# Pacing the Pool queue's indirect gathers and late scatters by the attention unit counter, and reordering the Pool loop around them

A Trainium2 kernel in raw Bass, reviewed for correctness before it was run.

## The reference

~~~python
import numpy as np
import jax
import jax.numpy as jnp
def _softmax(x, axis=-1):
    return jax.nn.softmax(x, axis=axis)
def _gelu(x):
    return jax.nn.gelu(x, approximate=True)
def _silu(x):
    return jax.nn.silu(x)
def _sigmoid(x):
    return jax.nn.sigmoid(x)
def _layernorm(x, axis=-1, eps=1e-05):
    m = jnp.mean(x, axis=axis, keepdims=True)
    v = jnp.var(x, axis=axis, keepdims=True)
    return (x - m) / jnp.sqrt(v + eps)
def _scatter_add(tgt, idx, src, axis=0):
    return tgt.at[idx].add(src)
def _segment_sum(src, seg, n):
    return jax.ops.segment_sum(src, seg, n)
kernel_name = 'mk_hybrid_d1_jaxref_r8_972ff3'
def setup_inputs(seed: int=0):
    np.random.seed(seed)
    _w = jnp.asarray
    def _L0_attn_a_setup():
        import jax, jax.numpy as jnp
        import numpy as np
        INV_SQRT2 = 0.7071067811865476
        def _haar_wavedec(x, level):
            details = []
            a = x
            for _ in range(level):
                e, o = (a[:, :, 0::2, :], a[:, :, 1::2, :])
                details.append((e - o) * INV_SQRT2)
                a = (e + o) * INV_SQRT2
            return [a] + details[::-1]
        def _haar_idwt_step(a, d):
            e = (a + d) * INV_SQRT2
            o = (a - d) * INV_SQRT2
            B, H, Lh, Dh = a.shape
            return jnp.stack([e, o], axis=3).reshape(B, H, 2 * Lh, Dh)
        key = jax.random.key(seed)
        ks = jax.random.split(key, 6)
        B, L, D, H, M = (8, 512, 128, 16, 3)
        Dh = D // H
        return {'query': jax.random.normal(ks[0], (B, L, D), jnp.float32), 'W_qkv': jax.random.normal(ks[1], (3 * D, D), jnp.float32) * 0.02, 'b_qkv': jnp.zeros((3 * D,), jnp.float32), 'W_out': jax.random.normal(ks[2], (D, D), jnp.float32) * 0.02, 'b_out': jnp.zeros((D,), jnp.float32), 'weight_q': jax.random.normal(ks[3], (H, M, Dh), jnp.float32), 'weight_v': jax.random.normal(ks[4], (H, M, Dh), jnp.float32)}
    _L0_attn_a_in = _L0_attn_a_setup()
    def _L0_attn_b_setup():
        import jax, jax.numpy as jnp
        import numpy as np
        D_MODEL = 128
        N_HEADS = 16
        WINDOW = 128
        TOPK_RATIO = 0.25
        N_GLOBAL = 64
        B, N = (2, 256)
        key = jax.random.key(seed)
        ks = jax.random.split(key, 8)
        s = 0.02
        return {'x': jax.random.normal(ks[0], (B, N, D_MODEL), jnp.float32), 'Wq': jax.random.normal(ks[1], (D_MODEL, D_MODEL), jnp.float32) * s, 'bq': jnp.zeros((D_MODEL,), jnp.float32), 'Wk': jax.random.normal(ks[2], (D_MODEL, D_MODEL), jnp.float32) * s, 'bk': jnp.zeros((D_MODEL,), jnp.float32), 'Wv': jax.random.normal(ks[3], (D_MODEL, D_MODEL), jnp.float32) * s, 'bv': jnp.zeros((D_MODEL,), jnp.float32), 'Wo': jax.random.normal(ks[4], (D_MODEL, D_MODEL), jnp.float32) * s, 'bo': jnp.zeros((D_MODEL,), jnp.float32), 'Ws': jax.random.normal(ks[5], (N_HEADS, D_MODEL), jnp.float32) * s, 'bs': jnp.zeros((N_HEADS,), jnp.float32)}
    _L0_attn_b_in = _L0_attn_b_setup()
    def _L0_ffn_setup():
        import jax, jax.numpy as jnp
        import numpy as np
        TOP_K = 2
        key = jax.random.key(seed)
        kx, kg, k1, k2 = jax.random.split(key, 4)
        B, T, D, E, H = (4, 128, 128, 8, 256)
        x = jax.random.normal(kx, (B, T, D), dtype=jnp.float32)
        Wg = jax.random.normal(kg, (D, E), dtype=jnp.float32) * 0.02
        W1 = jax.random.normal(k1, (E, D, H), dtype=jnp.float32) * 0.02
        W2 = jax.random.normal(k2, (E, H, D), dtype=jnp.float32) * 0.02
        return {'x': x, 'Wg': Wg, 'W1': W1, 'W2': W2}
    _L0_ffn_in = _L0_ffn_setup()
    _d = {'L0_attn_a_query': _L0_attn_a_in['query'], 'L0_attn_a_W_qkv': _L0_attn_a_in['W_qkv'], 'L0_attn_a_b_qkv': _L0_attn_a_in['b_qkv'], 'L0_attn_a_W_out': _L0_attn_a_in['W_out'], 'L0_attn_a_b_out': _L0_attn_a_in['b_out'], 'L0_attn_a_weight_q': _L0_attn_a_in['weight_q'], 'L0_attn_a_weight_v': _L0_attn_a_in['weight_v'], 'L0_attn_b_Wq': _L0_attn_b_in['Wq'], 'L0_attn_b_bq': _L0_attn_b_in['bq'], 'L0_attn_b_Wk': _L0_attn_b_in['Wk'], 'L0_attn_b_bk': _L0_attn_b_in['bk'], 'L0_attn_b_Wv': _L0_attn_b_in['Wv'], 'L0_attn_b_bv': _L0_attn_b_in['bv'], 'L0_attn_b_Wo': _L0_attn_b_in['Wo'], 'L0_attn_b_bo': _L0_attn_b_in['bo'], 'L0_attn_b_Ws': _L0_attn_b_in['Ws'], 'L0_attn_b_bs': _L0_attn_b_in['bs'], 'L0_ffn_Wg': _L0_ffn_in['Wg'], 'L0_ffn_W1': _L0_ffn_in['W1'], 'L0_ffn_W2': _L0_ffn_in['W2']}
    _x0 = _d['L0_attn_a_query']
    _d['L0_attn_a_query'] = jax.random.normal(jax.random.fold_in(jax.random.key(seed), 1), (4, 512, 128), dtype=_x0.dtype)
    del _x0
    return _d
def reference(L0_attn_a_query, L0_attn_a_W_qkv, L0_attn_a_b_qkv, L0_attn_a_W_out, L0_attn_a_b_out, L0_attn_a_weight_q, L0_attn_a_weight_v, L0_attn_b_Wq, L0_attn_b_bq, L0_attn_b_Wk, L0_attn_b_bk, L0_attn_b_Wv, L0_attn_b_bv, L0_attn_b_Wo, L0_attn_b_bo, L0_attn_b_Ws, L0_attn_b_bs, L0_ffn_Wg, L0_ffn_W1, L0_ffn_W2):
    def _L0_attn_a_ref(query, W_qkv, b_qkv, W_out, b_out, weight_q, weight_v):
        import jax, jax.numpy as jnp
        import numpy as np
        INV_SQRT2 = 0.7071067811865476
        def _haar_wavedec(x, level):
            details = []
            a = x
            for _ in range(level):
                e, o = (a[:, :, 0::2, :], a[:, :, 1::2, :])
                details.append((e - o) * INV_SQRT2)
                a = (e + o) * INV_SQRT2
            return [a] + details[::-1]
        def _haar_idwt_step(a, d):
            e = (a + d) * INV_SQRT2
            o = (a - d) * INV_SQRT2
            B, H, Lh, Dh = a.shape
            return jnp.stack([e, o], axis=3).reshape(B, H, 2 * Lh, Dh)
        B, L, D = query.shape
        H, M, Dh = weight_q.shape
        qkv = query @ W_qkv.T + b_qkv
        q = qkv[..., :D].reshape(B, L, H, Dh).transpose(0, 2, 1, 3)
        v = qkv[..., 2 * D:].reshape(B, L, H, Dh).transpose(0, 2, 1, 3)
        cq = _haar_wavedec(q, M)
        cv = _haar_wavedec(v, M)
        prod = []
        for j in range(M):
            wq = weight_q[None, :, j, None, :]
            wv = weight_v[None, :, j, None, :]
            prod.append(cq[j] * wq * (cv[j] * wv))
        prod.append(cq[M] * cv[M])
        a = prod[0]
        for d in prod[1:]:
            a = _haar_idwt_step(a, d)
        out = a.transpose(0, 2, 1, 3).reshape(B, L, D)
        return out @ W_out.T + b_out
    def _L0_attn_b_ref(x, Wq, bq, Wk, bk, Wv, bv, Wo, bo, Ws, bs):
        import jax, jax.numpy as jnp
        import numpy as np
        D_MODEL = 128
        N_HEADS = 16
        WINDOW = 128
        TOPK_RATIO = 0.25
        N_GLOBAL = 64
        B, N = (2, 256)
        Bx, Nx, C = x.shape
        H, D = (N_HEADS, C // N_HEADS)
        scale = 1.0 / jnp.sqrt(jnp.asarray(D, x.dtype))
        def heads(t):
            return t.reshape(Bx, Nx, H, D).transpose(0, 2, 1, 3)
        q = heads(x @ Wq.T + bq)
        k = heads(x @ Wk.T + bk)
        v = heads(x @ Wv.T + bv)
        attn = jnp.einsum('bhnd,bhmd->bhnm', q, k) * scale
        idx = jnp.arange(Nx)
        band = jnp.abs(idx[:, None] - idx[None, :]) <= WINDOW
        attn = jnp.where(band[None, None], attn, -jnp.inf)
        local_out = jnp.einsum('bhnm,bhmd->bhnd', jax.nn.softmax(attn, axis=-1), v)
        k_tokens = max(int(Nx * TOPK_RATIO), 1)
        scores = (x @ Ws.T + bs).transpose(0, 2, 1)
        top_idx = jax.lax.top_k(scores, k_tokens)[1]
        gather = lambda t: jnp.take_along_axis(t, top_idx[..., None], axis=2)
        k_t, v_t = (gather(k), gather(v))
        attn_t = jnp.einsum('bhnd,bhkd->bhnk', q, k_t) * scale
        topk_out = jnp.einsum('bhnk,bhkd->bhnd', jax.nn.softmax(attn_t, axis=-1), v_t)
        k_g, v_g = (k[:, :, :N_GLOBAL], v[:, :, :N_GLOBAL])
        attn_g = jnp.einsum('bhnd,bhgd->bhng', q, k_g) * scale
        global_out = jnp.einsum('bhng,bhgd->bhnd', jax.nn.softmax(attn_g, axis=-1), v_g)
        out = (local_out + topk_out + global_out) / 3.0
        out = out.transpose(0, 2, 1, 3).reshape(Bx, Nx, C)
        return out @ Wo.T + bo
    def _L0_ffn_ref(x, Wg, W1, W2):
        import jax, jax.numpy as jnp
        import numpy as np
        TOP_K = 2
        B, T, D = x.shape
        E = W1.shape[0]
        logits = jnp.einsum('btd,de->bte', x, Wg)
        probs = jax.nn.softmax(logits, axis=-1)
        top_w, top_i = jax.lax.top_k(probs, TOP_K)
        top_w = top_w / (jnp.sum(top_w, axis=-1, keepdims=True) + 1e-08)
        N = B * T
        oh = jax.nn.one_hot(top_i.reshape(N, TOP_K), E, dtype=x.dtype)
        combine = jnp.sum(oh * top_w.reshape(N, TOP_K)[..., None], axis=1)
        xt = x.reshape(N, D)
        h = jnp.einsum('td,edh->teh', xt, W1)
        h = jnp.square(jax.nn.relu(h))
        y = jnp.einsum('teh,ehd->ted', h, W2)
        out = jnp.einsum('te,ted->td', combine, y)
        return out.reshape(B, T, D)
    x = L0_attn_a_query
    x = x + _L0_attn_a_ref(_layernorm(x, axis=-1), L0_attn_a_W_qkv, L0_attn_a_b_qkv, L0_attn_a_W_out, L0_attn_a_b_out, L0_attn_a_weight_q, L0_attn_a_weight_v)
    x = x + _L0_ffn_ref(_layernorm(x, axis=-1), L0_ffn_Wg, L0_ffn_W1, L0_ffn_W2)
    x = x + _L0_attn_b_ref(_layernorm(x, axis=-1), L0_attn_b_Wq, L0_attn_b_bq, L0_attn_b_Wk, L0_attn_b_bk, L0_attn_b_Wv, L0_attn_b_bv, L0_attn_b_Wo, L0_attn_b_bo, L0_attn_b_Ws, L0_attn_b_bs)
    x = x + _L0_ffn_ref(_layernorm(x, axis=-1), L0_ffn_Wg, L0_ffn_W1, L0_ffn_W2)
    return x
_drawn_inputs = setup_inputs
def setup_inputs(seed=0):
    import zlib
    import numpy as np
    out = dict(_drawn_inputs(seed))
    spreads = {'L0_attn_a_b_qkv': (0.0, 0.436),
     'L0_attn_a_b_out': (0.0, 0.427),
     'L0_attn_b_bq': (0.0, 2.0),
     'L0_attn_b_bk': (0.0, 2.0),
     'L0_attn_b_bv': (0.0, 1.777),
     'L0_attn_b_bo': (0.0, 0.403),
     'L0_attn_b_bs': (0.0, 0.1)}
    factors = {'L0_attn_a_W_qkv': 3.551,
     'L0_attn_a_weight_q': 4.004,
     'L0_attn_a_weight_v': 3.992,
     'L0_attn_b_Wq': 23.223,
     'L0_attn_b_Wk': 24.367,
     'L0_attn_b_Wv': 8.0,
     'L0_attn_b_Ws': 64.0,
     'L0_ffn_Wg': 8.0,
     'L0_ffn_W1': 8.0,
     'L0_ffn_W2': 8.0}
    for name, (base, spread) in spreads.items():
        noise = np.random.default_rng([zlib.crc32(name.encode()), seed]).standard_normal(out[name].shape)
        drawn = base * np.exp(spread * noise) if base else spread * noise
        out[name] = jnp.asarray(drawn.astype(out[name].dtype))
    for name, factor in factors.items():
        out[name] = (out[name] * factor).astype(out[name].dtype)
    return out
~~~

## The kernel before

This version passed the check below.

Parts that the change does not touch are left out, as marked.

~~~python
from contextlib import ExitStack
import concourse.bass as bass
from concourse import mybir
F32 = mybir.dt.float32
F16 = mybir.dt.float16
BF16 = mybir.dt.bfloat16
ALU = mybir.AluOpType
ACT = mybir.ActivationFunctionType
AX_X = mybir.AxisListType.X
P = 128
B, L, D = 4, 512, 128
T = L // P
H, DH = 16, 8
GROUPS, HG = 4, 4
E, HID = 8, 256
HALVES = HID // P
N_GLOBAL = 64
K_TOP = L // 4
ROUNDS = K_TOP // 8
PICKS = 3 * ROUNDS - 1
REST = 16 * (11 + P // H)
LH = L // 2
SLOT = 32
K_W = SLOT // 2
KV_W = K_W + DH
LN_EPS = 1e-5
SCALE = float(1.0 / (DH ** 0.5))
KW = L + N_GLOBAL + K_TOP
KG0, KS0 = L, L + N_GLOBAL
PAIR_KEYS, TOP_KEYS = slice(L, L + 2 * N_GLOBAL), slice(L + 2 * N_GLOBAL, L + 2 * N_GLOBAL + K_TOP)
SPREADS = HG + HG // 2
TAKEN = -3.0e38
OFF = -1.0e30
SHIFT = 24
LOCAL, GLOBAL, TOP = range(3)
BANDS = [(0, 16, 0), (16, 32, 1), (32, 64, 2), (64, 128, None)]
GPAIR = 2
UNITS_Q = HG * (T + 1) + HG // GPAIR
GLOBAL_W, TOP_W = HG * T, HG * T + HG // GPAIR
UNITS = HG * T + HG + HG // 2
ROWS = T + 2
LEAD = 8
FIRST_LEAD = 4
PT_RING = 8
SCORE_RING = 3
PART = DH + 1
NG = B * GROUPS
# ... lines 48 to 58 left out
def q_order():
    local = [divmod(w, T) for w in range(GLOBAL_W)]
    order = {w: (GPAIR * n, T + 1) for n, w in enumerate((2, 5))} | {w: (i, T) for i, w in enumerate((8, 11, 14, 17))}
    return [order[w] if w in order else local.pop(0) for w in range(UNITS_Q)]
def q_unit(g, w):
# ... lines 64 to 70 left out
Q_ORDER = q_order()
def scored(u):
    if u < UNITS:
        return UNITS_Q + FIRST_LEAD + (u + 1) * (UNITS_Q + LEAD - FIRST_LEAD) // UNITS
    return min(NG * UNITS_Q, UNITS_Q + LEAD + (u + 1) * UNITS_Q // UNITS)
def scored_beside(g, u):
    return range(scored(g * UNITS + u - 1), scored(g * UNITS + u))
def row_unit(u):
    return min(u // HG, T + 1), u - HG * min(u // HG, T + 1)
def row_of(unit):
    g, u = divmod(unit, UNITS)
    return g * ROWS + min(u // HG, T + 1)
NORM_AT, KV_AT, AGAIN_AT = 9, 13, 20
KV_ONE = 2
PAIR = 2
ROWS_SEL = PAIR * SLOT
MORE_ROUNDS = {(g, u) for g in range(1, 5) for u in range(0, UNITS, 2)} | {(5, u) for u in (0, 2, 4)}
A_PERIOD = 3
LANE_BEFORE = {2: 0, 3: 2}
GATE_SPREAD = ((0, 1, 2, 3, 4, 5),)
IN_RING, Y_RING = 8, 4
READ = 4
ROW_W = D + 16
UNUSED = 4096
# ... lines 95 to 105 left out
EARLY = Wave("early", 2, 2)
LATE = Wave("late", 0, 3)
PAIRS = EARLY.first * E
NT_EARLY, NT = EARLY.nt, LATE.nt
WAVE = LATE.count
DENSE = (B - WAVE) * E
GATE_ONE = {1: (0, 1), 2: (2, 3), 3: (4, 5)}
ROUTE_PAIR, SLOTS_PAIR = {7: 2, 10: 3}, {7: 2, 10: 3}
TABLE_PAIR = {11: (0, 1), 12: (2,)}
C_PAIR = 8
ZERO_PAIR = {2: (1, 0), 3: (1, 1), 4: (1, 2), 5: (1, 3), 6: (0, 0), 7: (0, 1), 8: (0, 2), 9: (0, 3)}
C_TILE, SCORES_TILE, QKV_TILE, QK_TILE, VALUE_TILE = 2, 3, 7, {5: 0, 6: 1}, 4
ROUNDS_TILE = {i: 2 if i < 12 else 3 for i in range(4, NT_EARLY - 1)}
ROWS_TILE, STORE_TILE = 7, 12
C_AT = {(0, 11): ("turn", 2), (0, 16): ("turn", 3), (0, 18): ("score",),
        (1, 6): ("qkv", 2, 0), (1, 17): ("qkv", 2, 1), (2, 6): ("qkv", 2, 2), (2, 17): ("qkv", 2, 3),
        (3, 6): ("qkv", 3, 0), (3, 17): ("qkv", 3, 1), (4, 6): ("qkv", 3, 2), (6, 7): ("qkv", 3, 3)}
NORMS_C = {(0, 4): 2, (0, 7): 3}
BIAS_C = {3: 2, 7: 3}
TILES_AHEAD = (3, 2, 3, 3)
TILES_BESIDE = (5, 5, 5, 5, 0, 0, 0, 0)
SUM_AT = {6: (0, 1), 7: (2,)}
GATE_PARTS = 6
TAILS = {(4, 16): (0, 0), (5, 16): (0, 1), (6, 16): (0, 2), (7, 16): (0, 3),
         (8, 16): (1, 0), (9, 16): (1, 1), (10, 16): (1, 2), (11, 16): (1, 3),
         (12, 16): (2, 0), (12, 18): (2, 1), (13, 7): (2, 2), (13, 16): (2, 3)}
NORMS = {(6, 6): 0, (10, 6): 1, (13, 5): 2}
EXPS = {(7, 18): 0, (11, 18): 1, (13, 18): 2}
GATES = {(7, 19): (0, 0), (7, 21): (0, 1), (8, 1): (0, 2), (8, 3): (0, 3), (8, 5): (0, 4), (8, 6): (0, 5),
         (11, 19): (1, 0), (11, 21): (1, 1), (12, 1): (1, 2), (12, 3): (1, 3), (12, 5): (1, 4), (12, 6): (1, 5),
         (13, 19): (2, 0), (13, 21): (2, 1), (14, 1): (2, 2), (14, 3): (2, 3), (14, 5): (2, 4), (14, 6): (2, 5)}
ROUTES = {(8, 7): 0, (12, 7): 1, (14, 6): 2}
SLOTS_AT = {(8, 8): 0, (12, 8): 1, (14, 7): 2}
TABLE_STEPS = {(14, 11): 0, (14, 14): 1, (14, 17): 2}
SCATTERS = {9: (0, range(0, 4)), 10: (0, range(4, 8)), 13: (1, range(0, 8)), 14: (2, range(0, 8))}
SEL_GROUP, SEL_AT = 5, 7
def a_steps(n):
    if n < 2:
        yield 5 + n, 1
    for a in range(2, B):
        step = n + 1 - A_PERIOD * (a - 2)
        if (a, step) != (2, 0) and 0 <= step < 7:
            yield step, a
def shared_bank_uses():
    order = [("qk", 0), ("qk", 1), ("kv", 0), ("again", 0)]
    for g in range(NG):
        at = {NORM_AT: ("norm", g - 1)} if g else {KV_ONE: ("kv", 1)}
        if g + 2 < NG:
            at[qk_at(g)], at[KV_AT] = ("qk", g + 2), ("kv", g + 2)
        if g + 1 < NG:
            at[AGAIN_AT] = ("again", g + 1)
        if g == SEL_GROUP:
            at[SEL_AT] = ("sel",)
        for u in range(UNITS):
            if (g, u) in TAILS:
                at[u] = ("tail", *TAILS[g, u])
            if (g, u) in ROUTES:
                at[u] = ("route", ROUTES[g, u])
            if (g, u) in C_AT:
                at[u] = C_AT[g, u]
        order += [at[u] for u in sorted(at)]
    order += [("norm", NG - 1)] + [("tail", B - 1, k) for k in range(4)]
    uses = {}
    for u in order:
# ... lines 170 to 182 left out
def build(nc, x, w_qv, w_out, haar, haar_inv, chan, rows, w_gate, w1, w2, w_qkv, w_s, w_o,
          ident, band_q, band_k, tri, iota, tie, kshift, out):
    ctx = ExitStack()
    with ctx:
        def sb(name, shape, dt=F32):
            return ctx.enter_context(nc.sbuf_tensor(name, shape, dt))
        def sem(name):
            return ctx.enter_context(nc.semaphore(name))
        WQV = sb("WQV", [P, 2 * D])
        WOUT = sb("WOUT", [P, D])
        HAAR = sb("HAAR", [P, P])
        HINV = sb("HINV", [P, P])
        CHAN = sb("CHAN", [P, 10])
        BS = sb("BS", [P, 2])
        PLACE = sb("PLACE", [P, B * H])
        ROW = sb("ROW", [P, 5 * D])
        WG = sb("WG", [P, E])
# ... lines 200 to 202 left out
        WQKV = sb("WQKV", [P, 3 * D])
        WS = sb("WS", [P, SLOT + H])
        WO = sb("WO", [P, D])
        IDENT = sb("IDENT", [P, P])
        BANDQ = sb("BANDQ", [P, 3 * P])
        BANDK = sb("BANDK", [P, 2, P], BF16)
        POS = sb("POS", [P, T, P])
# ... lines 210 to 212 left out
        IDB = sb("IDB", [P, P], BF16)
        IDH = sb("IDH", [P, P], F16)
        TRI = sb("TRI", [P, 2, P], BF16)
        IOTA = sb("IOTA", [P, P], BF16)
        TIE = sb("TIE", [P, E, E])
        KSH = sb("KSH", [P, 3])
        WPROD = sb("WPROD", [P, 3])
        BQV = sb("BQV", [P, 2])
        HALF = sb("HALF", [P, T])
        ZERO = sb("ZERO", [P, 1])
        MEAN_C = sb("MEAN_C", [P, 2, T])
        X = sb("X", [P, B * T, D])
        XNT_ALL = sb("XNT_ALL", [P, B * L])
        COMB = sb("COMB", [P, B * T, E])
        QKV = sb("QKV", [P, B * T, 3 * D])
        VG = sb("VG", [P, B, D])
        STAT = {n: sb(f"STAT_{n}", [P, T, 6]) for n in "agctAG"}
        MV = {n: sb(f"MV_{n}", [P, T, 2]) for n in "agctAG"}
        VE = {n: sb(f"VE_{n}", [P, T]) for n in "agctAG"}
        RSTD = {n: sb(f"RSTD_{n}", [P, T]) for n in "agctAG"}
        XN = {n: sb(f"XN_{n}", [P, T, D]) for n in "agct"}
        XB = [sb(f"XB{n}", [P, T, D]) for n in range(2)]
        HXT = sb("HXT", [P, L])
        QS = sb("QS", [P, L])
        VS = sb("VS", [P, L])
        PR = sb("PR", [P, L])
        CS = sb("CS", [P, L])
        GM = sb("GM", [P, T])
        GL = sb("GL", [P, T, E])
        GE = sb("GE", [P, T, E])
        GP = sb("GP", [P, T, E])
        GT = sb("GT", [P, T, E, E])
        GQ = sb("GQ", [P, T, E, E])
        GR = sb("GR", [P, T, E])
        SC = sb("SC", [P, LH])
        SW = sb("SW", [P, LH])
        BEST = sb("BEST", [P, 2, K_TOP])
        FOUND = sb("FOUND", [P, K_TOP], mybir.dt.uint32)
        TSEB = sb("TSEB", [P, 2, K_TOP])
        HALF_B = sb("HALF_B", [P, 2, PAIR, H])
        FIRST_HALF = sb("FIRST_HALF", [P, PAIR, H])
        TOKEN = sb("TOKEN", [P, PAIR, H])
        CHOSEN = sb("CHOSEN", [P, B * H], mybir.dt.uint32)
        QST = [sb(f"QST{n}", [P, T, H, SLOT], F16) for n in range(2)]
        KST = [sb(f"KST{n}", [P, T, H, SLOT], F16) for n in range(2)]
        V32 = [sb(f"V32{n}", [P, T, H, SLOT]) for n in range(2)]
        KV = sb("KV", [P, T, H, KV_W])
        GOT = [sb(f"GOT{n}", [P, HG, KV_W]) for n in range(2)]
        GOT_K = [sb(f"GOT_K{n}", [P, HG, K_W]) for n in range(2)]
        VGZ = [sb(f"VGZ{n}", [P, H, SLOT]) for n in range(2)]
        ROOM = [sb(f"ROOM{n}", [P, 2 * L]) for n in range(2)]
        QT1 = [sb(f"QT1{n}", [P, L], F16) for n in range(2)]
        QT2 = [sb(f"QT2{n}", [P, L], F16) for n in range(2)]
        KALL = [sb(f"KALL{n}", [P, KW], F16) for n in range(2)]
        KZ_LATER = [[sb(f"KZ{n}{i}", [P, L]) for i in range(HG)] for n in "BC"]
        KZ = [[r[:, :].bitcast(F16) for r in (QS, VS, PR, HXT)],
              *([r[:, :].bitcast(F16) for r in later] for later in KZ_LATER)]
        VSEL = [sb(f"VSEL{n}", [P, HG, SLOT]) for n in range(3)]
        JUNK = [XN[n][:, :, :].rearrange("p t d -> p (t d)") for n in "ac"]
        PT = [sb(f"PT{n}", [P, L]) for n in range(PT_RING)]
        RELU = PT[0:4]
        HID_T = [PT[4:6], PT[6:8]]
        OS = sb("OS", [P, L])
        RD = sb("RD", [P, T * HG, 3])
        NRM = sb("NRM", [P, T * HG, 3, DH])
        AT = sb("AT", [P, T, D])
        ATT = CS
        CHAIN = [(HXT, QS, PR, CS), (KZ_LATER[0][0], KZ_LATER[0][1], KZ_LATER[0][2], KZ_LATER[0][3])]
        U32 = mybir.dt.uint32
        MSK = sb("MSK", [P, LATE.jt, E], BF16)
        IDX = sb("IDX", [P, 2, LATE.jt], U32)
        IDY = {w.tag: sb("IDY_" + w.tag, [P, n], U32) for w, n in ((EARLY, NT_EARLY), (LATE, Y_RING))}
        PIDX = sb("PIDX", [P, 1])
        EBASE = {w.tag: sb("EBASE_" + w.tag, [P, E]) for w in (EARLY, LATE)}
        K128 = sb("K128", [P, LATE.jt])
        TILEI = sb("TILEI", [P, NT])
        TABLE = sb("TABLE", [P, NT], mybir.dt.int32)
        small = XN["g"][:, :, :].rearrange("p t d -> p (t d)")
        GW, GK, GS = (small[:, n * T * E:(n + 1) * T * E].rearrange("p (t e) -> p t e", t=T) for n in range(3))
        NTE, FIRST, LAST, COUNT = (small[:, P + n * E:P + (n + 1) * E] for n in range(4))
        TE, TS = (small[:, 2 * P + n * NT:2 * P + (n + 1) * NT] for n in range(2))
        QKV_A, QKV_B = (QKV[:, lo:hi, :].rearrange("p n c -> p (n c)") for lo, hi in ((0, LATE.jt), (LATE.jt, B * T)))
        XROW = {"late": QKV_A[:, 0:2 * LATE.jt * ROW_W].rearrange("p (k j c) -> p k j c", k=2, j=LATE.jt)}
        QKV_A = QKV_A[:, 2 * LATE.jt * ROW_W:]
        YST = {"late": [QKV_A[:, n * D:(n + 1) * D] for n in range(Y_RING)]}
        XTS = {"late": [QKV_B[:, IN_RING * ROW_W + n * P:IN_RING * ROW_W + (n + 1) * P] for n in range(2)]}
        TR = {"late": [QKV_A[:, Y_RING * P + n * HID:Y_RING * P + (n + 1) * HID] for n in range(2)]}
        XT_IN = {"late": [QKV_B[:, n * ROW_W:(n + 1) * ROW_W] for n in range(IN_RING)]}
        TH = {"late": [ROOM[0][:, n * HID:(n + 1) * HID] for n in range(2)]}
        WST = {"late": [*KZ_LATER[0], *KZ_LATER[1]]}
        YB = {"late": [[r.rearrange("p (t d) -> p t d", t=T) for r in pair]
# ... lines 304 to 316 left out
        KV_ROWS = [nc.dram_tensor(f"kv_rows{b}", [L * H, KV_W], F32) for b in range(B)]
        XS = {w.tag: nc.dram_tensor("xs_" + w.tag, [w.slots, ROW_W], F32) for w in (EARLY, LATE)}
        YT = {w.tag: nc.dram_tensor("yt_" + w.tag, [2 * w.jt * P, D], F32) for w in (EARLY, LATE)}
        BANK = [ctx.enter_context(nc.psum_tensor(f"BANK{n}", [P, 512], F32)) for n in range(8)]
        UP_BANK, DOWN_BANK = BANK[0:2], BANK[2:4]
        A_BANK, C_BANK = BANK[4:7], BANK[7]
        OUT_BANK = BANK[0]
        P2_BANK = BANK[1:4]
        P1_BANK = BANK[4:7]
        MISC = BANK[7]
        T_BANK = {"early": BANK[0], "late": BANK[4]}
        U_BANK = {"early": BANK[1:3], "late": BANK[5:7]}
        D_BANK = {"early": BANK[3:5], "late": BANK[3:4]}
        IDLE_BANK = BANK[2]
        CHAIN_BANK = [BANK[4:7], (BANK[2], BANK[3], BANK[7])]
        MISC16 = MISC[:, :].bitcast(F16)
        names = """x0_in haar_in first_in x1_in x_in rest_in bias_ready consts_ready
# ... lines 334 to 337 left out
            zero_ready act_zero0 act_zero1 act_zero2 heads_zero keys_in0 keys_in1 top_keys_in0 top_keys_in1 stack stack_hi value_hi stack_v kv_ready kv_stored got0 got1 got_k p1_done max_done
            misc_full misc_free p2_done exp_done pv_done out_s att_done
            route x_sum
            t_xb t_mv t_rstd t_xn t_exp t_comb stored dve_step pool_step""".split()
        S = {n: sem(n) for n in names}
        F = [{n: sem(f"ffn{f}_{n}") for n in ("up", "relu", "square", "square_act", "down", "acc")}
             for f in range(2)]
        R = {w.tag: {n: sem(f"{w.tag}_{n}") for n in
# ... lines 346 to 349 left out
        TILE_IN = {w.tag: [R[w.tag][f"tile_in{n}"] for n in range(IN_RING)] for w in (EARLY, LATE)}
        Y_OUT = {w.tag: [R[w.tag][f"y_out{n}"] for n in range(Y_RING)] for w in (EARLY, LATE)}
        Y_IN = {w.tag: [R[w.tag][f"y_in{b}"] for b in range(w.count)] for w in (EARLY, LATE)}
        KEYS_IN = [S["keys_in0"], S["keys_in1"]]
        TOP_KEYS_IN = [S["top_keys_in0"], S["top_keys_in1"]]
        GOT_IN = [S["got0"], S["got1"]]
        USES = shared_bank_uses()
# ... lines 357 to 381 left out
        def stat_set(n, b):
            if n == "c":
                return "G" if b == B - 1 else "c"
            return n.upper() if n in "ag" and b % 2 else n
        def norm_tile(n, b, t):
            if n == "a":
# ... lines 388 to 399 left out
        def _(sp):
# ... lines 401 to 478 left out
            spread(1)
            for g in range(NG):
                if g % GROUPS == GROUPS - 1 and g // GROUPS + 1 < B:
                    store_rows(g // GROUPS + 1)
                if g >= 2:
# ... lines 484 to 490 left out
            sp.wait_ge(S["stack_v"], B)
            sp.wait_ge(S["p2_done"], (NG - 2) * UNITS)
            for n in range(NT):
                if n % READ == 0:
                    read = tile_numbers(LATE, n)
                if n == HG:
                    sp.wait_ge(S["p2_done"], (NG - 1) * UNITS)
                tile_load(LATE, n, read[n % READ])
            def store(b):
                sp.dma_start(out[:, seq(b), :], X[:, seq(b), :]).then_inc(S["stored"], 16)
            sp.wait_ge(S["p2_done"], NG * UNITS)
            results(LATE)
            for b in range(WAVE):
# ... lines 504 to 509 left out
        def _(pool):
            steps = Steps(pool, S["pool_step"])
            link = steps.link
            def rstd(n, b):
# ... lines 514 to 516 left out
                power = nc.gpsimd.tensor_tensor(RSTD[m][:, :], VE[m][:, :], HALF[:, :], ALU.pow)
                if n == "c" and b >= EARLY.first:
                    mean = MEAN_C[:, b - EARLY.first, :]
                    link(power)
# ... lines 521 to 536 left out
            def key_rows(b):
                pool.wait_ge(S["stack"], b + 1)
                pool.wait_ge(S["value_hi"], b + 1)
                kst = KST[b % 2][:].rearrange("p t h c -> p (t h c)").bitcast(F32).rearrange("p (n c) -> p n c", c=K_W)
                nc.gpsimd.tensor_copy(KV[:, :, :, 0:K_W].rearrange("p t h c -> p (t h) c"), kst).then_inc(S["kv_ready"], 1)
            def qkv_bias(b, g):
                pool.wait_ge(S["misc_free"], free("qkv", b, T - 1) + 1)
                x = QKV[:, seq(b), :]
                pool.wait_ge(S["att_done"], g)
                link(nc.gpsimd.tensor_tensor(VG[64:128, b, :], VG[64:128, b, :], ROW[64:128, 3 * D:4 * D], ALU.add))
                nc.gpsimd.tensor_tensor(x, x, ROW[:, D:4 * D].unsqueeze(1).to_broadcast([P, T, 3 * D]), ALU.add).then_inc(S["c_bias"], 1)
            def global_values(b):
                vgz = VGZ[b % 2]
                even = QKV[0:64, b * T, 2 * D:3 * D].rearrange("p (m two d) -> p m two d", two=2, d=DH)[:, :, 0, :]
                odd = VG[64:128, b, :].rearrange("p (m two d) -> p m two d", two=2, d=DH)[:, :, 1, :]
                pair = vgz[:, :, :].rearrange("p (m two) c -> p m two c", two=2)
                link(nc.gpsimd.tensor_copy(pair[0:64, :, 0, 2 * PART:2 * PART + DH], even))
                nc.gpsimd.tensor_copy(pair[64:128, :, 1, 2 * PART:2 * PART + DH], odd).then_inc(S["stack_v"], 1)
                pool.wait_ge(S["stack_v"], b + 1)
            def gather(g):
                if g % GROUPS == 0:
                    pool.wait_ge(S["kv_stored"], 16 * (g // GROUPS + 1))
                if g >= 2:
                    pool.wait_ge(S["got_k"], g - 1)
                for i in range(HG):
                    c = g * HG + i
                    nc.gpsimd.indirect_dma_start(
                        GOT[g % 2][:, i, :], None, KV_ROWS[g // GROUPS][:, :], bass.IndirectOffsetOnAxis(ap=CHOSEN[:, c:c + 1], axis=0),
                        bounds_check=L * H - 1, oob_is_err=False).then_inc(GOT_IN[g % 2], 16)
            def gathered(g):
                pool.wait_ge(GOT_IN[g % 2], got_done(g))
                if g >= 3:
                    pool.wait_ge(S["pv_done"], (g - 3) * ROWS + T + 1)
                if g >= 2:
                    pool.wait_ge(S["misc_full"], full("kv", g - 2))
                nc.gpsimd.tensor_copy(VSEL[g % 3][:, :, PART:PART + DH], GOT[g % 2][:, :, K_W:K_W + DH])
                nc.gpsimd.tensor_copy(GOT_K[g % 2][:, :, :], GOT[g % 2][:, :, 0:K_W]).then_inc(S["got_k"], 1)
            def attended(g):
                pool.wait_ge(S["misc_free"], free("norm", g) + 1)
                link(nc.gpsimd.tensor_tensor(SUM2[:, :, :], NRM[:, :, 0, :], NRM[:, :, 1, :], ALU.add))
                c = g % GROUPS * HG * DH
                o = AT[:, :, c:c + HG * DH].rearrange("p t (i d) -> p t i d", i=HG)
                two = SUM2[:, :, :].rearrange("p (t i) d -> p t i d", t=T)
                third = NRM[:, :, 2, :].rearrange("p (t i) d -> p t i d", t=T)
                nc.gpsimd.tensor_tensor(o, two, third, ALU.add).then_inc(S["att_done"], 1)
            def scatter(w, b, n):
                j, k = w.row_tiles(b).start + n // 2, n % 2
                if n == 0:
                    pool.wait_ge(R[w.tag]["zeroed"], 16)
                    pool.wait_ge(R[w.tag]["idx"], b - w.first + 1)
                    pool.wait_ge(R[w.tag]["twice"], b - w.first + 1)
                nc.gpsimd.indirect_dma_start(
                    XS[w.tag][:, :], bass.IndirectOffsetOnAxis(ap=IDX[:, k, j:j + 1], axis=0), XROW[w.tag][:, k, j, :], None,
                    bounds_check=w.slots - 1, oob_is_err=False).then_inc(R[w.tag]["scattered"], 16)
            def tile_out(w, n):
                slot = n % Y_RING
                pool.wait_ge(R[w.tag]["tile_y"], n + 1)
                if w is EARLY:
                    pool.wait_ge(R[w.tag]["tile_id"], n + 1)
                i = n if w is EARLY else slot
                nc.gpsimd.indirect_dma_start(
                    YT[w.tag][:, :], bass.IndirectOffsetOnAxis(ap=IDY[w.tag][:, i:i + 1], axis=0), YST[w.tag][slot], None,
                    bounds_check=2 * w.jt * P - 1, oob_is_err=False).then_inc(Y_OUT[w.tag][slot], 16)
            nc.gpsimd.memset(ZERO[:, :], 0.0).then_inc(S["zero_ready"], 1)
            link(nc.gpsimd.memset(HALF[:, :], -0.5))
            rstd("a", 0)
            rstd("a", 1)
            pool.wait_ge(S["x0_in"], 16)
            pool.wait_ge(S["x1_in"], 16)
            pool.wait_ge(S["first_in"], 16 * 8)
            pool.wait_ge(S["a_xn"], 2)
            for b in range(2):
                with_bias(b, 0).then_inc(S["a_xb"], 1)
            rstd("a", 2)
            rstd("g", 0)
            rstd("g", 1)
            pool.wait_ge(S["rest_in"], REST)
            nc.gpsimd.tensor_copy(BANDK[:, :, :], BANDK32[:, :].rearrange("p (s i) -> p s i", s=2))
            nc.gpsimd.tensor_copy(TRI[:, :, :], TRI32[:, :].rearrange("p (s i) -> p s i", s=2))
            nc.gpsimd.tensor_copy(IOTA[:, :], IOTA32[:, :])
# ... lines 617 to 626 left out
            pool.wait_ge(S["act_zero2"], 1)
            for vsel in VSEL:
                nc.gpsimd.memset(vsel[:, :, PART + DH:PART + DH + 1], 1.0)
            for v32, vgz in zip(V32, VGZ):
                nc.gpsimd.memset(v32[:, :, :, DH:DH + 1], 1.0)
                pair = vgz[:, :, :].rearrange("p (m two) c -> p m two c", two=2)
                link(nc.gpsimd.memset(pair[0:64, :, 0, 2 * PART + DH:3 * PART], 1.0))
                link(nc.gpsimd.memset(pair[64:128, :, 1, 2 * PART + DH:3 * PART], 1.0))
            rstd("g", 3)
            for b in range(2, B):
                for n in range(2 * T):
                    scatter(EARLY, b, n)
                    if (b, n) == (2, T - 1):
                        rstd("c", 0)
            stacks(0)
            rstd("c", 1)
            for n in range(NT_EARLY):
                tile_out(EARLY, n)
                if n == ROWS_TILE:
                    key_rows(0)
            for slot in range(Y_RING):
                pool.wait_ge(Y_OUT["early"][slot], 16 * slot_count(EARLY, slot))
            global_values(0)
            pool.wait_ge(S["sel_done"], 1)
            gather(0)
            gather(1)
            rstd("c", 2)
            rstd("c", 3)
            gathered(0)
            gathered(1)
            gather(2)
            for g in range(NG):
                if g == 1:
                    for a in range(2):
                        with_bias(a, 4).then_inc(S["t_xb"], 1)
                b = g // GROUPS
                for a in range(WAVE):
                    if (g, a) in ((6, 0), (10, 1), (13, 2)):
                        rstd("t", a)
                if g % GROUPS == 2 and b and b + 1 < B:
                    with_bias(b + 1, 4).then_inc(S["t_xb"], 1)
                if g + 2 < NG:
                    gathered(g + 2)
                if g:
                    attended(g - 1)
                if g in BIAS_C:
                    qkv_bias(BIAS_C[g], g)
                if g % GROUPS == 0 and b + 1 < B:
                    stacks(b + 1)
                    key_rows(b + 1)
                    global_values(b + 1)
                if g == SEL_GROUP:
                    pool.wait_ge(S["sel_done"], 2)
                if g + 3 < NG:
                    gather(g + 3)
                if g in SCATTERS:
                    for n in SCATTERS[g][1]:
                        scatter(LATE, SCATTERS[g][0], n)
            attended(NG - 1)
            for n in range(NT):
                tile_out(LATE, n)
                if n == tiles_ahead(1)[-1]:
                    rstd("t", B - 1)
        @block.scalar
        def _(act):
            def a_step(s, a):
                hxt, qs, _, cs = CHAIN[a == 1]
                bank = CHAIN_BANK[a == 1]
                if s == 0:
                    act.wait_ge(S["a_haar"], a + 1)
                    nc.scalar.copy(hxt[:, :], bank[0][:, :]).then_inc(S["a_haar_s"], 1)
                elif s == 1:
                    act.wait_ge(S["a_qv"], 2 * a + 1)
                    src = bank[1][:, :].rearrange("p (t c) -> p t c", t=T)
                    dst = qs[:, :].rearrange("p (t c) -> p t c", t=T)
                    for lo, hi, w in BANDS:
                        if w is None:
                            nc.scalar.copy(dst[:, :, lo:hi], src[:, :, lo:hi]).then_inc(S["a_q_s"], 1)
                        else:
                            nc.scalar.activation(dst[:, :, lo:hi], src[:, :, lo:hi], ACT.Identity, scale=WPROD[:, w:w + 1],
                                                 bias=BQV[:, 0:1] if w == 0 else 0.0)
                elif s == 2:
                    act.wait_ge(S["a_coef"], a + 1)
# ... lines 710 to 796 left out
            def tile_step(w, i):
                if w is EARLY and i:
                    tile_y(w, i - 1)
                if i + 1 < w.nt:
# ... lines 801 to 895 left out
            def probability(g, u):
                r, n = row_unit(u)
                u += g * UNITS
                act.wait_ge(S["p2_done"], u + 1)
                if u >= PT_RING:
                    act.wait_ge(S["pv_done"], row_of(u - PT_RING) + 1)
# ... lines 902 to 910 left out
            transposed_again(0)
            for g in range(NG):
                b = g // GROUPS + 1
                for u in range(UNITS):
                    probability(g, u)
                    if g + 2 < NG:
                        if u == qk_at(g) + 1:
                            queries_qk(g + 2)
# ... lines 919 to 922 left out
                    if (g, u) in EXPS:
                        t_exp(EXPS[g, u])
                    if u == 2 and g:
                        outputs(g - 1)
                    if u == 8 and b < B:
                        if g % GROUPS == 0:
                            stack_first_parts(b)
# ... lines 930 to 939 left out
                    if (g, u) in NORMS_C:
                        c_normalized(NORMS_C[g, u])
                    if u == AGAIN_AT and g + 1 < NG:
                        transposed_again(g + 1)
            outputs(NG - 1)
            s = F[1]
            tile_copy(LATE, 0)
# ... lines 947 to 964 left out
        def _(dve):
# ... lines 966 to 988 left out
            def gate_part(n, b, part):
# ... lines 990 to 1010 left out
                elif part == 4:
# ... lines 1012 to 1016 left out
                    else:
                        weights(COMB[:, seq(b), :]).then_inc(S[n + "_comb"], 1)
                elif part == 5 and w:
                    for k in range(2):
                        link(nc.vector.scalar_tensor_tensor(out=GK, in0=GR[:, :, :], scalar=float(k), in1=GW,
# ... lines 1022 to 1032 left out
            def places_of_rows(w, b):
                j = w.row_tiles(b)
                for k in range(2):
                    link(nc.vector.scalar_tensor_tensor(out=GK, in0=GR[:, :, :], scalar=float(k), in1=GS,
                                                        op0=ALU.is_equal, op1=ALU.mult))
                    with nc.allow_low_precision(reason="row numbers, whole and below 2 ** 24"):
                        last = nc.vector.reduce_sum(IDX[:, k, j], GK, AX_X)
                    if k == 0:
# ... lines 1041 to 1150 left out
            def picks(w, count):
                sc, sw = SC[0:ROWS_SEL, 0:LH], SW[0:ROWS_SEL, 0:LH]
                for n in range(taken[w], min(taken[w] + count, PICKS)):
                    k, step = divmod(n, 3)
                    if n == 0 and w:
                        dve.wait_ge(S["misc_free"], free("score") + 1)
                    elif n == 0:
# ... lines 1158 to 1215 left out
            def divide(g):
# ... lines 1217 to 1222 left out
                nc.vector.tensor_tensor(NRM[:, :, :, :], v[:, :, :, 0:DH],
                                        RD[:, :, :].unsqueeze(3).to_broadcast([P, T * HG, 3, DH]),
                                        ALU.mult).then_inc(S["misc_free"], 1)
            def maxima(units):
                for v in units:
                    g, w = divmod(v, UNITS_Q)
                    maximum(g, w)
# ... lines 1230 to 1252 left out
            for n in range(PAIRS):
# ... lines 1254 to 1264 left out
                if n in SLOTS_PAIR:
# ... lines 1266 to 1268 left out
                    places_of_rows(EARLY, a)
                if e == 0 and b:
                    dve.wait_ge(S["g_comb"], b + 1)
                dve.wait_ge(s["down"], n + 1)
# ... lines 1273 to 1317 left out
            maxima(range(UNITS_Q, UNITS_Q + FIRST_LEAD))
            for g in range(NG):
                for u in range(UNITS):
                    maxima(scored_beside(g, u))
                    if (g, u) in MORE_ROUNDS:
                        picks(1, 1)
                        if taken[1] == PICKS:
                            both_orders(1)
                    if g == 0 and u == KV_ONE + 1:
                        chosen_keys(1)
                    if (g, u) == (7, 1):
# ... lines 1329 to 1344 left out
                    if (g, u) in NORMS:
                        tail(NORMS[g, u], 2)
                    if u == NORM_AT + 1 and g:
                        divide(g - 1)
                    if u == KV_AT + 1 and g + 2 < NG:
                        chosen_keys(g + 2)
                    if (g, u - 1) in TAILS:
                        a, k = TAILS[g, u - 1]
                        if k != 2:
                            tail(a, k)
            divide(NG - 1)
            s = F[1]
            for k in range(4):
                for i in tiles_ahead(k):
                    if k >= 2 and i == tiles_ahead(k)[-1]:
                        tail(B - 1, k)
                    tile_y(LATE, i)
                if k == 1:
                    tail(B - 1, k)
            for m in range(DENSE):
                for i in tiles_beside(m, 0):
                    tile_y(LATE, i)
                    if m == 0 and i < tiles_beside(m, 0)[0] + 2:
                        gate_part("t", B - 1, 2 * (i - tiles_beside(m, 0)[0]))
                        gate_part("t", B - 1, 2 * (i - tiles_beside(m, 0)[0]) + 1)
# ... lines 1370 to 1386 left out
        def _(pe):
# ... lines 1388 to 1564 left out
            def p2(g, r, n):
                u = g * UNITS + r * HG + n
                bank = P2_BANK[u % SCORE_RING]
                if u >= SCORE_RING:
# ... lines 1569 to 1582 left out
                else:
                    last = mm(bank[:, :], KZ[g % 3][GPAIR * n][:, PAIR_KEYS], QT2[g % 2][:, :], start=True, stop=True)
                last.then_inc(S["p2_done"], 1)
            def pv(g, r):
                count = HG // 2 if r == T + 1 else HG
                u = g * UNITS + r * HG
                pe.wait_ge(S["exp_done"], u + count)
                if r == T:
                    pe.wait_ge(S["got_k"], g + 1)
                if r == 0 and g:
                    pe.wait_ge(S["out_s"], g)
                par = g // GROUPS % 2
# ... lines 1595 to 1624 left out
            def turn_orders(bank):
                for n, rows_n in enumerate((BEST, TSEB)):
                    for k in range(2):
                        lo = (2 * n + k) * ROWS_SEL
# ... lines 1629 to 1726 left out
            pe.wait_ge(S["sel_done"], 1)
            for g in range(NG):
                for u in range(UNITS):
                    r, n = row_unit(u)
                    if u == 0:
                        pe.wait_ge(S["misc_free"], free("again", g) + 1)
                    p2(g, r, n)
                    for v in scored_beside(g, u):
                        p1(*divmod(v, UNITS_Q))
                    if n == 1 and r:
                        pv(g, r - 1)
                    elif n == 1 and g:
                        pv(g - 1, T + 1)
                    if u == qk_at(g) and g + 2 < NG:
                        transpose_qk(g + 2)
                    if g == 0 and u == KV_ONE:
                        turn_keys(1)
                    kind, *which = C_AT.get((g, u), ("none",))
# ... lines 1745 to 1750 left out
                    if (g, u) == (SEL_GROUP, SEL_AT):
                        pe.wait_ge(S["sel_found"], 2)
                        pe.wait_ge(S["misc_free"], free("sel"))
                        turn_orders(MISC).then_inc(S["misc_full"], 1)
                    if u == NORM_AT and g:
                        norm(g - 1)
                    if (g, u) in ROUTES:
# ... lines 1758 to 1760 left out
                        route(LATE, a, MISC).then_inc(S["misc_full"], 1)
                    if u == KV_AT and g + 2 < NG:
                        turn_keys(g + 2)
                    if (g, u) in TAILS:
                        tail(*TAILS[g, u])
                    if u == AGAIN_AT and g + 1 < NG:
                        transpose_again(g + 1)
            pv(NG - 1, T + 1)
            tile_turn(LATE, 0)
            tile_up(LATE, 0)
            norm(NG - 1)
            s = F[1]
            tile_turn(LATE, 1)
# ... lines 1774 to 1801 left out
def kernel(**inputs):
# ... lines 1803 to 1806 left out
    A, M, W = "L0_attn_a_", "L0_attn_b_", "L0_ffn_"
# ... lines 1808 to 1852 left out
    args = {n: nc.dram_tensor(n, v.shape, mybir.dt.from_np(v.dtype), kind="ExternalInput").ap()
            for n, v in arrays.items()}
    out = nc.dram_tensor("out", (B * L, D), F32, kind="ExternalOutput").ap()
# ... lines 1856 to 1860 left out
~~~

## The change

The Pool engine issues the top-key gathers and the late-wave row scatters as indirect DMAs, until now in bursts as soon as their inputs allowed. The change spreads them out: each gather from group 3 on, and each late scatter, waits for a chosen `p2_done` count so that it falls beside a particular score unit. In five groups the gather moves ahead of `attended`, each late sequence's eight scatters are split over two groups, and `gathered(0)` runs before `gather(1)`. Data, indices and buffers stay the same; only when the Pool queue issues work changes.

~~~diff
--- before.py
+++ after.py
@@ -136,10 +136,12 @@
          (13, 19): (2, 0), (13, 21): (2, 1), (14, 1): (2, 2), (14, 3): (2, 3), (14, 5): (2, 4), (14, 6): (2, 5)}
 ROUTES = {(8, 7): 0, (12, 7): 1, (14, 6): 2}
 SLOTS_AT = {(8, 8): 0, (12, 8): 1, (14, 7): 2}
 TABLE_STEPS = {(14, 11): 0, (14, 14): 1, (14, 17): 2}
-SCATTERS = {9: (0, range(0, 4)), 10: (0, range(4, 8)), 13: (1, range(0, 8)), 14: (2, range(0, 8))}
+SCATTERS = {9: (0, 0, (11, 14, 17, 20)), 10: (0, 4, (11, 14, 17, 20)), 12: (1, 0, (12, 15, 18, 21)), 13: (1, 4, (11, 14, 17, 20)),
+            14: (2, 0, (11, 14, 17, 20)), 15: (2, 4, (1, 4, 7, 10))}
 SEL_GROUP, SEL_AT = 5, 7
+GATHER_AT, GATHER_EARLY = ((12, 15, 18, 20), (2, 5, 8, 11)), (1, 2, 6, 9, 10)
 def a_steps(n):
     if n < 2:
         yield 5 + n, 1
     for a in range(2, B):
@@ -558,8 +560,10 @@
                     pool.wait_ge(S["kv_stored"], 16 * (g // GROUPS + 1))
                 if g >= 2:
                     pool.wait_ge(S["got_k"], g - 1)
                 for i in range(HG):
+                    if g >= 3:
+                        pool.wait_ge(S["p2_done"], (g - 3) * UNITS + GATHER_AT[(g - 3) in GATHER_EARLY][i] + 1)
                     c = g * HG + i
                     nc.gpsimd.indirect_dma_start(
                         GOT[g % 2][:, i, :], None, KV_ROWS[g // GROUPS][:, :], bass.IndirectOffsetOnAxis(ap=CHOSEN[:, c:c + 1], axis=0),
                         bounds_check=L * H - 1, oob_is_err=False).then_inc(GOT_IN[g % 2], 16)
@@ -587,8 +591,14 @@
                     pool.wait_ge(R[w.tag]["twice"], b - w.first + 1)
                 nc.gpsimd.indirect_dma_start(
                     XS[w.tag][:, :], bass.IndirectOffsetOnAxis(ap=IDX[:, k, j:j + 1], axis=0), XROW[w.tag][:, k, j, :], None,
                     bounds_check=w.slots - 1, oob_is_err=False).then_inc(R[w.tag]["scattered"], 16)
+            def late_scatters(g):
+                if g in SCATTERS:
+                    a, first, units = SCATTERS[g]
+                    for n, u in enumerate(units):
+                        pool.wait_ge(S["p2_done"], g * UNITS + u + 1)
+                        scatter(LATE, a, first + n)
             def tile_out(w, n):
                 slot = n % Y_RING
                 pool.wait_ge(R[w.tag]["tile_y"], n + 1)
                 if w is EARLY:
@@ -648,26 +658,30 @@
                 pool.wait_ge(Y_OUT["early"][slot], 16 * slot_count(EARLY, slot))
             global_values(0)
             pool.wait_ge(S["sel_done"], 1)
             gather(0)
+            gathered(0)
             gather(1)
             rstd("c", 2)
             rstd("c", 3)
-            gathered(0)
             gathered(1)
             gather(2)
             for g in range(NG):
                 if g == 1:
                     for a in range(2):
                         with_bias(a, 4).then_inc(S["t_xb"], 1)
+                if g == NG - 1:
+                    late_scatters(g)
                 b = g // GROUPS
                 for a in range(WAVE):
                     if (g, a) in ((6, 0), (10, 1), (13, 2)):
                         rstd("t", a)
                 if g % GROUPS == 2 and b and b + 1 < B:
                     with_bias(b + 1, 4).then_inc(S["t_xb"], 1)
                 if g + 2 < NG:
                     gathered(g + 2)
+                if g in GATHER_EARLY:
+                    gather(g + 3)
                 if g:
                     attended(g - 1)
                 if g in BIAS_C:
                     qkv_bias(BIAS_C[g], g)
@@ -676,13 +690,12 @@
                     key_rows(b + 1)
                     global_values(b + 1)
                 if g == SEL_GROUP:
                     pool.wait_ge(S["sel_done"], 2)
-                if g + 3 < NG:
+                if g + 3 < NG and g not in GATHER_EARLY:
                     gather(g + 3)
-                if g in SCATTERS:
-                    for n in SCATTERS[g][1]:
-                        scatter(LATE, SCATTERS[g][0], n)
+                if g < NG - 1:
+                    late_scatters(g)
             attended(NG - 1)
             for n in range(NT):
                 tile_out(LATE, n)
                 if n == tiles_ahead(1)[-1]:
~~~

## The check

The check is the build for the chip, then a run in the instruction-level simulator with its race detector on. The run must end, and the outputs must be finite and agree with the reference within bounds. The ways it can end:

A. it passes
B. a data race: two accesses to the same memory (SBUF, PSUM or DRAM) that nothing orders, a PSUM bank conflict among them
C. a semaphore race: a wait that different increments can meet, or an increment or clear that is not ordered with a wait and can change what the wait sees
D. deadlock or hang: instructions wait on each other for ever, whether the build finds the cycle, the simulator stops, or the run times out
E. NaN or inf turns up in an output or on the way
F. wrong values: finite, but they differ from the reference by more than the check allows
G. a read of memory that was never written or still holds another tile's data, or an access out of bounds
H. the build refuses the kernel: no space, an operand or instruction that the hardware rules do not allow, or a check of the builder such as low-precision accumulation
I. the chip stops the program with an error

## The review, before the run

**Deadlock is the main risk**, because Pool now waits on PE progress while PE waits on Pool.

`UNITS` is 16+4+2 = 22. `p2` does one `last.then_inc(S["p2_done"], 1)` per unit, so the final count is 352. The new targets include 12\*22+22 = 286 for group 12, and the largest is 15\*22+11 = 341 for group 15. All are reachable, and only PE increments this semaphore.

*Late-placed gathers.* In iteration g, `gather(g+3)` waits up to unit 20 of group g.
- PE needs these from Pool by then: `got_k` for `turn_keys(g+2)` at unit 13, from `gathered(g+2)`; `got_k >= g+1` in `pv(g, T)`; `stacks` and `key_rows`. All are issued earlier in the same iteration or before it.
- The next `gathered(g+3)` already waits for `pv_done >= g*ROWS + T + 1`, which comes from `pv(g, 4)` at unit 21. The new wait at unit 20 is therefore no stricter.

*Early-placed gathers, g in (1, 2, 6, 9, 10).* `attended(g-1)` now follows p2 unit 11 of group g.
- It already needed `divide(g-1)`, which DVE does at unit 10.
- The next `divide`, the natural user of `att_done` for reusing `NRM`, is at (g+1, 10).
- The first tail of sequences 0, 1 and 2 is at (4,16), (8,16) and (12,16). Groups 4, 8 and 12 are not early, so their `attended` still precedes the paced gather.
- `qkv_bias` is in groups 3 and 7, `stacks`/`key_rows` in 0, 4 and 8, and the second `sel_done` wait in 5. No early group skips one of them.

*`kv_stored`.* `gather(4)` and `gather(12)` now wait for it before `attended(0)` and `attended(8)`.
- `store_rows(1)` and `store_rows(3)` stand at the head of SP iterations 3 and 11. They come after the key spreads for groups 2 and 10, which those groups need at their start.
- The rows come from `key_rows` in Pool iterations 0 and 8. Nothing visible ties them to the delayed `att_done`.

*Work after the paced block.* `rstd("t", a)` in iterations 6, 10 and 13 can be held until (5,20), (9,20) and (12,21). DVE uses it at (6,6), (10,6) and (13,5), always later.

*Last group.* `late_scatters(15)` precedes `attended(14)` and ends at unit 10. Norm 14 is at unit 9, and `attended(13)` ran before `late_scatters(14)`, so `divide(14)` can proceed.

**Least trusted place:** the first half of sequence 1 moves from iteration 13 to 12. It waits for `idx >= 2` (slots at (12,8), fine) and `twice >= 2`, whose producer is not shown. Gate part 5 for that sequence is at (12,6), and normalization is at (10,6). A producer tied to either of these is early enough. Only one stuck behind DVE's (13,5) would close a cycle through `rstd("t", 2)`.

**GOT ring.** `gather(g)` writes `GOT[g%2]` after `got_k >= g-1`, which is the completion of `gathered(g-2)`. In the new prologue `gather(2)` needs `got_k >= 1`, and `gathered(0)` has run. Each `GOT_IN` semaphore still has only one group's four increments in flight. Safe.

**VSEL and GOT_K.** The `pv_done` and `misc_full` waits in `gathered` are untouched. Safe.

**CHOSEN.** `gather(8)` is in iteration 5, after `sel_done >= 2`. Safe.

**Scatter counts.** Sequences 0, 1 and 2 each get n = 0–3 and 4–7, 24 in all as before. Only n = 0 carries the readiness waits, and it is issued first. The two `late_scatters` calls are exclusive on g, so nothing is issued twice.

**XROW and IDX held longer.** With `LATE.jt` = 12, `XROW` occupies 3456 of QKV_A's 4608 columns. `YST` and `TR` start after it, and `XT_IN` and `XTS` lie in QKV_B. `IDX` columns differ per late sequence. Reading them as late as (15,10) meets no visible writer. SP's tile loads must wait for the total scatter count, which is unchanged and finishes without those loads.

**Indexing.** `GATHER_AT[(g - 3) in GATHER_EARLY]` picks the tuple by bool, and g-3 is the issuing iteration. Correct.

**Numerics, shapes, dtypes, capacity.** No arithmetic or tile changes.

Chances: A 88%, B 3%, C 1%, D 5%, E 0.5%, F 1%, G 0.5%, H 0.5%, I 0.5%.

Forecast: A

## The result

The version passed the check.

## An earlier try

An earlier version of this change failed with a data race:

~~~text
RaceCondition: Serialization hazard (Pool instruction with Q7 core 4 reading SBUF partitions 64-79 then Pool instruction with Q7 core 0 reading SBUF partitions 64-79): the earlier instruction completes at semaphore $159 >= 128 and engine Pool has only waited for $159 >= 64 when the current instruction issues; two Q7 cores both reading, or both writing, the same 16 SBUF partitions at the same time can corrupt data and hang the Pool engine (seen on trn2 hardware). Make the Pool engine wait for the earlier instruction's completion before it issues the current one.
Earlier instruction:
I-1598 :  PL DMACopy out=[dt.float32@GOT1_set+72:[[96, 128], [1, 24]]] in=[dt.float32@kv_rows0_set:[[24, 8192], [1, 24]], dt.uint32@CHOSEN_set+15:[[64, 128], [1, 1]], R[Pool_val_8191_1596]] queue=qPoolDynamic mode=Copy oob_is_err=False cce_op=AluOpType.bypass single_packet=False ant_dge_precooked=False  update:S[got1]+=16
Current instruction:
I-1607 :  PL TensorCopy wait:S[pool_step]>=23 out=[dt.float32@VGZ1_set+32818:[[512, 64], [64, 8], [1, 8]]] in=[dt.float32@VG_set+32904:[[512, 64], [16, 8], [1, 8]]]  update:S[stack_v]++1
~~~

From that version to this one:

~~~diff
--- before.py
+++ after.py
@@ -134,19 +134,19 @@
 GATES = {(7, 19): (0, 0), (7, 21): (0, 1), (8, 1): (0, 2), (8, 3): (0, 3), (8, 5): (0, 4), (8, 6): (0, 5),
          (11, 19): (1, 0), (11, 21): (1, 1), (12, 1): (1, 2), (12, 3): (1, 3), (12, 5): (1, 4), (12, 6): (1, 5),
          (13, 19): (2, 0), (13, 21): (2, 1), (14, 1): (2, 2), (14, 3): (2, 3), (14, 5): (2, 4), (14, 6): (2, 5)}
 ROUTES = {(8, 7): 0, (12, 7): 1, (14, 6): 2}
 SLOTS_AT = {(8, 8): 0, (12, 8): 1, (14, 7): 2}
 TABLE_STEPS = {(14, 11): 0, (14, 14): 1, (14, 17): 2}
 SCATTERS = {9: (0, 0, (11, 14, 17, 20)), 10: (0, 4, (11, 14, 17, 20)), 12: (1, 0, (12, 15, 18, 21)), 13: (1, 4, (11, 14, 17, 20)),
             14: (2, 0, (11, 14, 17, 20)), 15: (2, 4, (1, 4, 7, 10))}
 SEL_GROUP, SEL_AT = 5, 7
-GATHER_AT = (2, 5, 8, 11)
+GATHER_AT, GATHER_EARLY = ((12, 15, 18, 20), (2, 5, 8, 11)), (1, 2, 6, 9, 10)
 def a_steps(n):
     if n < 2:
         yield 5 + n, 1
     for a in range(2, B):
         step = n + 1 - A_PERIOD * (a - 2)
         if (a, step) != (2, 0) and 0 <= step < 7:
             yield step, a
 def shared_bank_uses():
     order = [("qk", 0), ("qk", 1), ("kv", 0), ("again", 0)]
@@ -556,19 +556,19 @@
                 nc.gpsimd.tensor_copy(pair[64:128, :, 1, 2 * PART:2 * PART + DH], odd).then_inc(S["stack_v"], 1)
                 pool.wait_ge(S["stack_v"], b + 1)
             def gather(g):
                 if g % GROUPS == 0:
                     pool.wait_ge(S["kv_stored"], 16 * (g // GROUPS + 1))
                 if g >= 2:
                     pool.wait_ge(S["got_k"], g - 1)
                 for i in range(HG):
                     if g >= 3:
-                        pool.wait_ge(S["p2_done"], (g - 3) * UNITS + GATHER_AT[i] + 1)
+                        pool.wait_ge(S["p2_done"], (g - 3) * UNITS + GATHER_AT[(g - 3) in GATHER_EARLY][i] + 1)
                     c = g * HG + i
                     nc.gpsimd.indirect_dma_start(
                         GOT[g % 2][:, i, :], None, KV_ROWS[g // GROUPS][:, :], bass.IndirectOffsetOnAxis(ap=CHOSEN[:, c:c + 1], axis=0),
                         bounds_check=L * H - 1, oob_is_err=False).then_inc(GOT_IN[g % 2], 16)
             def gathered(g):
                 pool.wait_ge(GOT_IN[g % 2], got_done(g))
                 if g >= 3:
                     pool.wait_ge(S["pv_done"], (g - 3) * ROWS + T + 1)
                 if g >= 2:
@@ -673,30 +673,31 @@
                     late_scatters(g)
                 b = g // GROUPS
                 for a in range(WAVE):
                     if (g, a) in ((6, 0), (10, 1), (13, 2)):
                         rstd("t", a)
                 if g % GROUPS == 2 and b and b + 1 < B:
                     with_bias(b + 1, 4).then_inc(S["t_xb"], 1)
                 if g + 2 < NG:
                     gathered(g + 2)
-                if g + 3 < NG and g != SEL_GROUP:
+                if g in GATHER_EARLY:
                     gather(g + 3)
                 if g:
                     attended(g - 1)
                 if g in BIAS_C:
                     qkv_bias(BIAS_C[g], g)
                 if g % GROUPS == 0 and b + 1 < B:
                     stacks(b + 1)
                     key_rows(b + 1)
                     global_values(b + 1)
                 if g == SEL_GROUP:
                     pool.wait_ge(S["sel_done"], 2)
+                if g + 3 < NG and g not in GATHER_EARLY:
                     gather(g + 3)
                 if g < NG - 1:
                     late_scatters(g)
             attended(NG - 1)
             for n in range(NT):
                 tile_out(LATE, n)
                 if n == tiles_ahead(1)[-1]:
                     rstd("t", B - 1)
         @block.scalar
~~~

## Which parts matter

Each of these was run through the same check:

- the change without its part at lines 562 to 562 (from `c = g * HG + i`) of the kernel before: passed the check

## Why

**Pool against Pool is what decides.** The earlier try failed here. Its report names a gather reading `CHOSEN_set+15` into `GOT1_set+72`. Column 15 is `g * HG + i` = 3\*4+3, so this is the last DMA of `gather(3)`, issued in Pool trip 0. The second instruction updates `stack_v` and writes `VGZ1`: the odd copy of `global_values(1)`, also trip 0. By the report, Q7 core 4 reads partitions 64-79 for the gather and core 0 reads them for the copy. Pool had waited for 64 (`gather(1)`), not 128 (`gather(3)`).

The full-width operations in between are not reported, nor is the even copy on partitions 0-63. This fits cores being counted from an instruction's start partition, which is an inference. If so, the Pool operations to suspect, among those shown in the trips, are the ones starting at partition 64: the odd copy in `global_values`, and the `VG[64:128, b, :]` add in `qkv_bias`.

**Where those operations now stand.** `global_values(b + 1)` runs in trips 0, 4 and 8, `qkv_bias` in trips 3 and 7. `GATHER_EARLY` is `(1, 2, 6, 9, 10)` and contains none of them. In those five trips the gather comes after the half-width operation, through `if g + 3 < NG and g not in GATHER_EARLY:`.

The gather of the previous trip is also finished by then. Trip g calls `gathered(g + 2)`, whose `pool.wait_ge(GOT_IN[g % 2], got_done(g))` covers the gather issued in trip g-1. `gathered(0)` and `gathered(1)` before trip 0, and `gathered(2)` early in trip 0, close the three prologue gathers.

In the other direction, `global_values` ends with `pool.wait_ge(S["stack_v"], b + 1)`. In `qkv_bias` the half add is inside `link(...)`. The body of `link` is left out, but the reported copy follows a linked one and carries a wait on `pool_step`.

**Late scatters** begin in trip 9, after the last half-width operation shown, in trip 8. The early tile stores are closed by the `Y_OUT["early"]` waits before `global_values(0)`.

**The slip that breaks it** is to hoist the gather in every trip except `SEL_GROUP`, as the earlier try did. Trip 0 then raced. Trips 3, 4, 7 and 8 had the same order; whether they too would be reported was not run.

**The gather's pacing waits are not what passes the check.** Without the added `p2_done` wait in `gather`, the kernel also passed. So the different unit numbers cannot be what this version needs; the reordering is. The risk the waits brought was deadlock. `p2_done` reaches 16\*22 = 352, and the largest targets are 285 for a gather, in trip 12, and 341 for a scatter, in trip 15. In an early trip Pool is held until p2 unit 11, then runs `attended(g - 1)`, which needs `divide(g - 1)` at DVE unit 10. In a late trip it is held until unit 20, after `gathered(g + 2)` has given PE what unit 13 needs. The pass confirms that no cycle closes.

**Scatter waits** stay on n = 0 of each sequence, which is still issued first. Each sequence still issues eight.

**Not settled.** No run leaves out the prologue reordering or the scatter pacing, so whether either is needed is open. Why trips 11 and 12 are not early is not shown; neither contains a half-width operation. The producer of `twice` is left out, so its order rests on the pass.

## On a chip

The failed try's message says that two Q7 cores reading the same 16 partitions at the same time can corrupt data and hang the Pool engine, as seen on trn2 hardware, so the order kept here matters there; which core serves a half-width copy rests on that message alone. Nothing shown measures whether spreading the gathers and scatters saves time on a chip.

## The review in hindsight

The forecast was right. The deadlock work decided it: the `p2_done` targets were compared, by kind, with what PE and DVE need from Pool before that unit, and this held.

There is a real gap. The hazard nearest to this change, two Q7 cores on the same partitions while a Pool indirect DMA is in flight beside another Pool instruction, was not examined. The review did list the right trips: "`stacks`/`key_rows` in 0, 4 and 8" and "`qkv_bias` is in groups 3 and 7", and concluded "No early group skips one of them." It used that only to show that no work was delayed into a cycle. It did not ask what those functions read while a gather is outstanding.

The code offered the question: `VG[64:128, b, :]` in `qkv_bias` and in `global_values`, which runs beside `stacks` and `key_rows`, next to a gather that reads `CHOSEN` on all partitions. The same list of trips would then have answered the suspicion for the code shown, together with the `GOT_IN` wait in `gathered(g + 2)`. Its 3% for B therefore did not rest on a check of this hazard.

## What to carry to other kernels

When indirect DMAs move within the Pool stream, list every Pool instruction between the issue and the wait on that DMA's semaphore, and look for those that start at another partition. The Trainium skill's "GPSIMD Engine Reference" says that consecutive Pool instructions do not hold the Q7 cores to one another, and the failed try shows that even two reads of the same 16 partitions by different Q7 cores are reported. A pacing wait placed before the issue does not cover the DMA's own completion: the failed try paced `gather(3)` by `p2_done` and still raced.
